# A change to a kernel

A Trainium2 kernel in raw Bass. Each change is traced through the code before it is run; then its result is given, and at the end why.

## The inputs

From the reference program:

~~~python
kernel_name = 'mk_gnn_preln_d2_gnn_r16_6fbc54'
~~~

The reference program's inputs, by name, type and shape:

~~~text
x: float32 [6250, 64]
src: int32 [200000]
dst: int32 [200000]
edge_attr_16: float32 [200000, 16]
L0_gnn_Wl1: float32 [64, 64]
L0_gnn_Wr1: float32 [64, 64]
L0_gnn_a1: float32 [4, 16]
L0_gnn_b1: float32 [64]
L0_gnn_Wl2: float32 [64, 64]
L0_gnn_Wr2: float32 [64, 64]
L0_gnn_a2: float32 [4, 16]
L0_gnn_b2: float32 [64]
L0_gnn_Wl3: float32 [64, 64]
L0_gnn_Wr3: float32 [64, 64]
L0_gnn_a3: float32 [4, 16]
L0_gnn_b3: float32 [64]
L1_gnn_W_edge: float32 [64, 16]
L1_gnn_b_edge: float32 [64]
L1_gnn_W1: float32 [64, 64]
L1_gnn_b1: float32 [64]
L1_gnn_gamma: float32 [64]
L1_gnn_beta: float32 [64]
L1_gnn_W2: float32 [64, 64]
L1_gnn_b2: float32 [64]
~~~

## The kernel

This version passes the check below. Parts that the changes do not touch are left out, as marked.

~~~python
from contextlib import ExitStack
import numpy as np
import concourse.bass as bass
from concourse import mybir
ALU = mybir.AluOpType
ACT = mybir.ActivationFunctionType
AX = mybir.AxisListType
F32 = mybir.dt.float32
BF16 = mybir.dt.bfloat16
F32R = mybir.dt.float32r
I16 = mybir.dt.int16
I32 = mybir.dt.int32
P = 128
N, C, H, O = 6250, 64, 4, 16
E, KE = 200000, 16
LAYERS = 3
G = 16
J = 1568
TURNS = J // G
PAIRS = TURNS // 2
SHARES = ((0, 2), (2, 4))
GE = SHARES[-1][1]
GD = G - GE
EP = P * J
B = 49
NB = P * B
GB = 7
GROUPS = B // GB
EC = GE * P
HOT = GB * EC
PARTS = 2
ROUND = 1.5 * 2.0 ** 23
G1 = G + 1
HO = O + 1
HALF = HO // 2 + 1
V = H * HO
TW = C + H
WW = TW + C
ROW = V + H
SR = 196
SROWS = EP // SR
ZERO_ROW = EP
# ... lines 43 to 46 left out
def build(nc, t):
    with ExitStack() as ctx:
        def sb(name, shape, dt=F32):
            return ctx.enter_context(nc.sbuf_tensor("sb_" + name, shape, dt))
        def sem(name):
            return ctx.enter_context(nc.semaphore(name))
        def two(name):
            return [sem(f"{name}{k}") for k in range(2)]
# ... lines 55 to 62 stand in the diff
        hots = nc.dram_tensor("hots", (TURNS, P, HOT), BF16, kind="Internal").ap()
        marks_runs = marks[0:EP, :].rearrange("(p j) c -> p (j c)", p=P)
        state_runs = state_rows[0:EP, :].rearrange("(p j) c -> p (j c)", p=P)
        agg_runs = agg_rows[0:EP, :].rearrange("(p j) c -> p (j c)", p=P)
# ... lines 67 to 76 left out
        with ExitStack() as early:
            hot_f = [early.enter_context(nc.sbuf_tensor(f"sb_hot_f{k}", [P, max(HOT, B * ROW)], F32)) for k in range(2)]
# ... lines 79 to 84 left out
        node_rows = hot_f[0][:, 0:B * ROW].rearrange("p (b r) -> p b r", b=B)
# ... lines 86 to 91 left out
        at = PARTS * B * TW
# ... lines 93 to 99 left out
        attr = wide[:, at:at + 4 * P].rearrange("p (k e) -> p k e", k=2)
        assert at + 4 * P <= 2 * NB + 256
        ident = sb("ident", [P, P])
        node_no = sb("node_no", [P, B])
# ... lines 104 to 110 stand in the diff
        b_all = sb("b_all", [P, LAYERS * C])
# ... lines 112 to 118 left out
        same = sb("same", [P, TURNS, G1])
        neg = sb("neg", [P, TURNS, G1])
        run_f = sb("run_f", [P, 8])
# ... lines 122 to 128 stand in the diff
        xr_first = sb("xr_first", [P, C])
        fin_s = sb("fin_s", [P, V])
        fin_m = sb("fin_m", [P, HO, H])
        rm = sb("rm", [P, P + 1])
        rs = sb("rs", [P, P + 1])
        rf = sb("rf", [P, P])
# ... lines 135 to 141 stand in the diff
        idx = sb("idx", [P, 2, G], I32)
# ... lines 143 to 150 left out
        lr = sb("lr", [P, G, C])
        e_in = sb("e_in", [P, 2, H, G1])
        m_run = sb("m_run", [P, 2, H, G1])
        wf_arg = sb("wf_arg", [P, 2, H, G])
        v_in = sb("v_in", [P, V, G1])
        v_g = sb("v_g", [P, G, C])
        s_run = sb("s_run", [P, V, G1])
        turn_out = sb("turn_out", [P, 2, G, ROW])
# ... lines 159 to 166 left out
        v_denom = v_turn[:, C:V, :]
# ... lines 168 to 171 left out
        pG = ctx.enter_context(nc.psum_tensor("pG", [P, 4, 512], F32))
        pT, pP = pG[:, 0:2, :], pG[:, 2:4, :]
        pB = ctx.enter_context(nc.psum_tensor("pB", [P, 2048], F32))
        xr = pB[:, 0:C * G].rearrange("p (c g) -> p c g", g=G)
        at = C * G
        f_flat = pB[:, at:at + HALF * H * G1]
        f_half = f_flat.rearrange("p (o h g) -> p o h g", h=H, g=G1)
        at += HALF * H * G1
# ... lines 180 to 185 stand in the diff
        group_sum = sb("group_sum", [C, GROUPS + 1])
        s_x, s_const, s_dst, s_weights = sem("x_in"), sem("constants_in"), sem("dst_in"), sem("weights_in")
        s_zero, s_filled, s_wblk0 = sem("zeros_ready"), sem("tables_zeroed"), sem("w_blk_zeroed")
# ... lines 189 to 209 left out
        s_passed = sem("waits_passed")
# ... lines 211 to 213 left out
        s_args, s_w, s_f, s_v = sem("softmax_args_ready"), sem("w_ready"), sem("f_ready"), sem("sums_inputs_ready")
        s_e_carried = sem("max_carried")
        s_sums, s_out, s_stored = sem("sums_scanned"), sem("turn_out_ready"), two("turn_stored")
        s_turn = sem("dve_turn_steps")
# ... lines 218 to 224 stand in the diff
        s_attr, s_ea, s_ea_used = two("attr_in"), two("ea_ready"), sem("ea_used")
# ... lines 226 to 232 left out
        def chain(eng, signal, base=0):
            count = [0]
            def done(ins):
                count[0] += 1
                ins.then_inc(signal, 1)
# ... lines 238 to 244 stand in the diff
            sp.dma_start(dst_i, t["dst_edges"]).then_inc(s_dst, 16)
# ... lines 246 to 248 left out
            sp.dma_start(ident[:, :], t["identity"]).then_inc(s_const, 16)
# ... lines 250 to 255 stand in the diff
            sp.dma_start(b_all[:, :], t["b_rows"].partition_broadcast(P)).then_inc(s_weights, 16)
# ... lines 257 to 259 left out
            sp.dma_start(be_all[:, :], t["b_edge"].partition_broadcast(P)).then_inc(s_weights, 16)
            sp.dma_start(b2_all[:, :], t["b2"].partition_broadcast(P)).then_inc(s_weights, 16)
# ... lines 262 to 267 left out
            zeros = node_rows.rearrange("p b c -> p (b c)")
            for i in range(4):
                sp.dma_start(marks_runs[:, i * (B * C):(i + 1) * (B * C)], zeros[:, 0:B * C]).then_inc(s_filled, 16)
# ... lines 271 to 273 left out
            sp.dma_start(split_all, splitters.partition_broadcast(P)).then_inc(s_split_in, 16)
            with sp.Fori(4, J * C // (B * C)) as i:
                sp.dma_start(marks_runs[:, bass.ds(i * (B * C), B * C)], zeros[:, 0:B * C]).then_inc(s_filled, 16)
            sp.wait_ge(s_rank, 1)
            sp.dma_start(ranks[0:1].unsqueeze(0), ranks_i[0:1, 1, 0:1]).then_inc(s_rank_out, 16)
# ... lines 279 to 325 left out
            def tables_out(l):
                for g in range(GROUPS):
                    sl = slice(g * GB, (g + 1) * GB)
                    sp.wait_ge(s_xlxr, l * GROUPS + (g + 1))
                    sp.dma_start(xl_table.rearrange("(p b) c -> p b c", p=P)[:, sl, :], XL[:, sl, :]).then_inc(s_tab_l, 16)
                    sp.dma_start(xr_table.rearrange("(p b) c -> p b c", p=P)[:, sl, :], XR[:, sl, :]).then_inc(s_tab_r, 16)
                sp.wait_ge(s_marked, (l + 1) * (16 * B))
                sp.sem_inc(s_passed, 1)
# ... lines 334 to 354 left out
                store_turn(turn, turn, turn % 2)
# ... lines 356 to 361 stand in the diff
                load_hot(k, k)
            with sp.Fori(1, LAYERS) as l:
                tables_out(l)
                sp.wait_ge(s_wide[1], l * TURNS + 1)
                sp.sem_inc(s_passed, 1)
# ... lines 367 to 396 left out
            for g in range(GROUPS):
                sl = slice(g * GB, (g + 1) * GB)
                sp.wait_ge(s_final, g + 1)
                sp.dma_start(result[:, sl, :], XR[:, sl, :]).then_inc(s_result, 16)
            sp.wait_ge(s_result, 16 * GROUPS)
        @block.gpsimd
        def _(pool):
# ... lines 404 to 406 left out
            def scatter(table, index, src):
                return pool.indirect_dma_start(out=table, out_offset=bass.IndirectOffsetOnAxis(ap=index, axis=0),
                                               in_=src, in_offset=None)
            for g in range(GROUPS):
# ... lines 411 to 417 stand in the diff
                pool.wait_ge(s_idx[k], (use + 1) * 16)
                pool.sem_inc(s_passed, 1)
                for j in blocks:
                    gather(xl[:, k, j, :], xl_table, idx[:, k, j:j + 1]).then_inc(s_xl[k], 16)
            with pool.Fori(0, LAYERS) as l:
                for g in range(GROUPS):
                    pool.wait_ge(s_xlxr, l * GROUPS + (g + 1))
                    pool.sem_inc(s_passed, 1)
                    for b in range(g * GB, (g + 1) * GB):
                        scatter(marks, first_edge[:, b:b + 1], XR[:, b, :]).then_inc(s_marked, 16)
                pool.wait_ge(s_tab_r, (l + 1) * (16 * GROUPS))
                pool.wait_ge(s_tab_l, (l + 1) * (16 * GROUPS))
                pool.sem_inc(s_passed, 1)
                gather(xr_first[:, :], xr_table, run_first[:, 0:1]).then_inc(s_xr_first, 16)
                with pool.Fori(0, PAIRS) as i:
                    for k in range(2):
                        turn_gathers(l * PAIRS + i, k, range(GD))
                pool.wait_ge(s_stored[0], (l + 1) * (16 * PAIRS))
# ... lines 436 to 446 stand in the diff
            pool.wait_ge(s_tab_l, 16 * (LAYERS * GROUPS + 1))
            with pool.Fori(0, PAIRS) as i:
                for k in range(2):
                    turn_gathers(i + LAYERS * PAIRS, k, range(GD))
# ... lines 451 to 459 stand in the diff
        def place(psum, i):
            return psum[:, i // 4, (i % 4) * P:(i % 4 + 1) * P]
        def product_place(i):
# ... lines 463 to 469 stand in the diff
            pe.wait_ge(s_weights, 16 * 9)
            pe.wait_ge(s_contT, 3)
            def pe_gather(copied, q, k):
                pe.wait_ge(s_rows[q], copied)
                pe.sem_inc(s_passed, 1)
                if q:
                    pe.wait_ge(s_pg[q - 1], copied + 1)
                    pe.sem_inc(s_passed, 1)
                for a in range(*SHARES[q]):
                    for m in range(GB):
                        for part in range(PARTS):
                            product = pe.matmul(pG[:, a, 0:GB * TW], hot[k][:, m, a * P:(a + 1) * P],
# ... lines 482 to 489 stand in the diff
                    for i in range(GB):
                        product = pe.transpose(place(pT, i)[0:C, :], h[:, g * GB + i, :], ident[:, :])
                    product.then_inc(s_hT, 1)
                    pe.wait_ge(s_hTc, l * GROUPS + (g + 1))
                    pe.wait_ge(s_xlxr, l * GROUPS + g)
                    pe.sem_inc(s_passed, 1)
                    for i in range(GB):
# ... lines 497 to 502 stand in the diff
                    for k in range(2):
                        for q in range(len(SHARES)):
                            pe.wait_ge(s_wide[q], l * TURNS + 2 * i + (k + 1))
                            pe.sem_inc(s_passed, 1)
                            pe_gather(l * TURNS + 2 * i + k, q, k)
                pe.wait_ge(s_fin, l + 1)
                pe.sem_inc(s_passed, 1)
                pe.transpose(pT[0:V, 0, 0:P], fin_s[:, :], ident[:, :])
                pe.transpose(pT[0:V, 0, P:2 * P], fin_m[:].rearrange("p o h -> p (o h)"), ident[:, :]).then_inc(s_finT, 1)
                pe.wait_ge(s_rsc, l + 1)
# ... lines 513 to 520 stand in the diff
            with pe.Fori(0, PAIRS) as i:
                for k in range(2):
                    for q in range(len(SHARES)):
                        pe.wait_ge(s_wide[q], 2 * i + (LAYERS * TURNS + k + 1))
                        pe.sem_inc(s_passed, 1)
# ... lines 526 to 528 left out
                    pe.sem_inc(s_passed, 1)
# ... lines 530 to 533 left out
            pe.wait_ge(s_fin, LAYERS + 1)
            pe.transpose(pT[0:C, 0, 0:P], fin_s[:, 0:C], ident[:, :]).then_inc(s_finT, 1)
# ... lines 536 to 541 stand in the diff
                for i in range(GB):
                    product = pe.transpose(place(pT, i)[0:C, :], h[:, g * GB + i, :], ident[:, :])
# ... lines 544 to 561 left out
        def _(act):
            def copy(out, in_):
                return act.activation(out, in_, ACT.Copy)
# ... lines 565 to 573 stand in the diff
                act.wait_ge(s_sel[q], selected)
                act.wait_ge(s_used[k], used)
                lo, hi = SHARES[q]
                copy(xl[:, k, GD + lo:GD + hi, :], pG[:, lo:hi, 0:TW]).then_inc(s_rows[q], 1)
            def turn_masks(turn, k):
                copy(pick_turn[:, k], pick[:, :, bass.ds(turn * GE, GE)]).then_inc(s_mask, 1)
            def spread_same(scanned, turn):
                act.wait_ge(s_xr, scanned)
                copy(same_c[:, :, 1:G], same[:, bass.ds(turn, 1), 2:G1].to_broadcast([P, C, G - 1])).then_inc(s_same, 1)
            def spread_neg(turn):
                copy(neg_h[:, :, :], neg[:, bass.ds(turn, 1), :].to_broadcast([P, H, G1])).then_inc(s_e_carried, 1)
            def turn_marks(marked, k):
                act.wait_ge(s_mark[k], marked)
                copy(xr[:, :, 1:G], mark[:, k, 1:G, :].rearrange("p g c -> p c g")).then_inc(s_xrin, 1)
            def widen(ready, filled, used, k, q):
                act.wait_ge(ready[k], filled)
                act.sem_inc(s_passed, 1)
                act.wait_ge(s_pg[q], used)
                act.sem_inc(s_passed, 1)
                lo, hi = SHARES[q]
                copy(hot[k][:, :, lo * P:hi * P], staged[k][:, :, lo * P:hi * P]).then_inc(s_wide[q], 1)
# ... lines 595 to 608 left out
                    widen(s_hot_in, (l * PAIRS + i) * 16 - (PAIRS - 2) * 16, used, k, 1)
# ... lines 610 to 618 stand in the diff
                rows = turn_out[:, k].rearrange("p g r -> p (g r)")[:, 0:G * C]
                copy(rows.rearrange("p (g c) -> p g c", g=G), lin_run[:, :, 1:G1].rearrange("p c g -> p g c")).then_inc(s_out, 1)
                act.wait_ge(s_out, all_done)
                act.dma_start(agg_runs[:, bass.ds(turn * (G * C), G * C)], rows).then_inc(s_stored[k], 16)
            def sums_factors():
                act.activation(v_denom, wf_arg[:, 0], ACT.Exp)
                return act.activation(f_half[:, :, :, 1:G1], wf_arg[:, 1].unsqueeze(1).to_broadcast([P, HALF, H, G]), ACT.Exp)
            def sums_carry():
                copy(v_in[:, :, 0:1], s_run[:, :, G:G1])
            def attention_turn(l, i, k, fresh=False, ahead=3):
                use = l * PAIRS + i
# ... lines 630 to 632 left out
                if not last:
                    act.wait_ge(s_added, turn_all + 1)
                    copy(xr_carry[:, :].unsqueeze(2), xr[:, :, G - 1:G]).then_inc(s_xr_carried, 1)
                act.wait_ge(s_args, turn_all + 1)
                act.activation(w_turn, wf_arg[:, 0], ACT.Exp).then_inc(s_w, 1)
                if last:
# ... lines 639 to 644 stand in the diff
                    turn_marks((use + k + 1) * 16, 1 - k)
                    act.wait_ge(s_used[k], use + 1)
                    sums_factors().then_inc(s_f, 1)
                    rows_copied(turn_all + 2, use + k, 0, 1 - k)
                    copy(v_turn[:, 0:C, :].rearrange("p c g -> p g c"), v_g[:].rearrange("p g (h o) -> p g o h", h=H)).then_inc(s_v, 1)
                    copy(e_in[:, 0, :, 0:1], m_run[:, k, :, G:G1])
                    spread_neg(turn + 1)
                    if ahead >= 2:
                        widen_second(l, i, k, fresh)
                        spread_same(turn_all + 2, turn + 2)
# ... lines 655 to 664 stand in the diff
                for g in range(GROUPS):
                    act.wait_ge(s_hT, l * GROUPS + (g + 1))
                    copy(hT[:, 0:4, :], pT[0:C, 0, :].rearrange("p (i q) -> p i q", i=4))
                    copy(hT[:, 4:GB, :], pT[0:C, 1, 0:3 * P].rearrange("p (i q) -> p i q", i=3)).then_inc(s_hTc, 1)
# ... lines 669 to 678 left out
                spread_neg(0)
# ... lines 680 to 686 stand in the diff
                act.wait_ge(s_parts, (l + 1) * GROUPS)
                act.sem_inc(s_passed, 1)
                act.wait_ge(s_tab_l, (l + 1) * (16 * GROUPS))
                act.sem_inc(s_passed, 1)
# ... lines 691 to 711 left out
                act.activation(rt[0:V, :], ra[0:V, 1, :], ACT.Exp).then_inc(s_rexp, 1)
                act.wait_ge(s_marg, l + 1)
                act.activation(mw[:, :, :], mw[:, :, :], ACT.Exp).then_inc(s_mexp, 1)
# ... lines 715 to 719 left out
            def linear_turn(i, k, first=False, last=False):
                use = i + LAYERS * PAIRS
# ... lines 722 to 760 left out
            for g in range(GROUPS):
                sl = slice(g * GB * P, (g + 1) * GB * P)
# ... lines 763 to 766 left out
            for g in range(GROUPS):
                sl = slice(g * GB * P, (g + 1) * GB * P)
                act.activation(zT[:, sl], uT[:, sl], ACT.Relu, bias=bn[:, 8:9], scale=bn[:, 7:8]).then_inc(s_y, 1)
        @block.vector
        def _(dve):
            tt, ts, cp, red = dve.tensor_tensor, dve.tensor_scalar, dve.tensor_copy, dve.tensor_reduce
            def over(ap, n):
                return ap.unsqueeze(len(ap.shape)).to_broadcast(list(ap.shape) + [n])
# ... lines 775 to 789 left out
            dve.memset(node_rows, 0.0).then_inc(s_zero, 1)
# ... lines 791 to 801 left out
            cp(split_s[:, :], dst_i.rearrange("p (k r) -> p k r", r=SR)[:, :, SR - 1]).then_inc(s_split, 1)
# ... lines 803 to 810 left out
            cp(cont_in[:, 0, :], run_f[:, 1:2].to_broadcast([P, P]))
            cp(cont_in[:, 1, :], run_f[:, 2:3].to_broadcast([P, P])).then_inc(s_contT, 1)
            done(tt(split_hit[:, 0:SROWS], dst_i[:, 0:SROWS], run_f[:, 0:1].to_broadcast([P, SROWS]), ALU.is_equal)); last()
            done(red(run_f[:, 4:5], split_hit[:, 0:SROWS], AX.X, ALU.add)); last()
# ... lines 815 to 821 stand in the diff
            cp(run_row[:, :], run_f[:, 4:5])
# ... lines 823 to 831 stand in the diff
            ts(cont_neg[:, :], cont[:, :], -NEG, NEG, ALU.mult, ALU.add).then_inc(s_contT, 1)
            dve.wait_ge(s_src, 32)
            for n_i, tmp, out in ((pe_src, pe_tmp, pe_code), (pe_src_r, src_r_flat, src_r_flat)):
                done(ts(tmp, n_i, 1.0 / GB, -3.0 / GB, ALU.mult, ALU.add)); last()
                done(ts(tmp, tmp, ROUND, None, ALU.add)); last()
                if out is pe_code:
                    ts(out, tmp, -ROUND, None, ALU.add).then_inc(s_code_cut, 1)
# ... lines 839 to 853 left out
            def count_searched(g):
                sl = slice(g * GB, (g + 1) * GB)
# ... lines 856 to 859 left out
            for g in range(GROUPS):
# ... lines 861 to 863 left out
                part = ranks_f[:, 0, g * GB:(g + 1) * GB]
                done(ts(part, part, float(SROWS - 1), None, ALU.min)); last()
                cp(search_row[:, g * GB:(g + 1) * GB], part).then_inc(s_srow, 1)
# ... lines 867 to 870 left out
            done(ts(ranks_f[:, 0, :], ranks_f[:, 0, :], float(SR), None, ALU.mult)); last()
# ... lines 872 to 877 stand in the diff
            done(ts(ranks_f[:, 3, :], ranks_f[:, 0, :], -1.0, float(ZERO_ROW + 1), ALU.mult, ALU.add)); last()
            done(tt(ranks_f[:, 3, :], ranks_f[:, 3, :], ranks_f[:, 2, :], ALU.mult)); last()
# ... lines 880 to 888 left out
            def build_one_hot(built, k, widened=None):
                dve.wait_ge(s_hot_out[k], built * 16)
                dve.sem_inc(s_passed, 1)
# ... lines 892 to 894 left out
                dve.sem_inc(s_passed, 1)
# ... lines 896 to 898 left out
            def select_stage(k, q, stage):
                lo, hi = SHARES[q]
                n = (3, 2, 1)[stage] * TW
                at = (4, 2, 1)[stage] * TW
# ... lines 903 to 916 left out
            def cut_parts(g, base):
                done, last, steps = chain(dve, s_part_steps, base + g * 2)
                src = XL[:, g * GB:(g + 1) * GB, :].rearrange("p b c -> p (b c)")
                sl = slice(g * GB * TW, (g + 1) * GB * TW)
# ... lines 921 to 929 left out
            def scan_xr(turn_all):
# ... lines 931 to 933 left out
                dve.tensor_tensor_scan(xr_flat, same_c[:].rearrange(flat3), xr_flat, 0.0, ALU.mult, ALU.add).then_inc(s_xr, 1)
            def scan_sums(factors, lo, hi):
                return dve.tensor_tensor_scan(s_run[:, lo:hi, :].rearrange(flat3), factors[:, 0:(hi - lo) * G1],
                                              v_in[:, lo:hi, :].rearrange(flat3), 0.0, ALU.mult, ALU.add)
            def linear_sums(turn_all):
                dve.wait_ge(s_out, turn_all)
                scan_sums(same_half, 0, C // 2)
                scan_sums(same_half, C // 2, C).then_inc(s_sums, 1)
            def attention_turn(l, i, k, last=False, build=False):
                use = l * PAIRS + i
# ... lines 944 to 949 left out
                dve.wait_ge(s_xl[k], (use + 1) * (16 * GD))
# ... lines 951 to 958 left out
                                            0.0, ALU.add, ALU.max)); steps_done()
                done(tt(e_in[:, 1, :, 1:G1], m_run[:, k, :, 0:G], neg_h[:, :, 1:G1], ALU.add)); steps_done()
                tt(wf_arg[:], e_in[:, :, :, 1:G1], blocks(m_run[:, k, :, 1:G1], 2), ALU.subtract).then_inc(s_args, 1)
# ... lines 962 to 973 stand in the diff
                    dve.wait_ge(s_mask, turn_all + 2)
                    dve.sem_inc(s_passed, 1)
                    dve.wait_ge(s_pg[0], turn_all + 2)
                    dve.sem_inc(s_passed, 1)
                    select_stage(1 - k, 0, 0).then_inc(s_pick, 1)
                    dve.wait_ge(s_pick, picks + 1)
                    dve.wait_ge(s_w, turn_all + 1)
                    dve.wait_ge(s_v, turn_all)
                    tt(v_g[:].rearrange("p g (h o) -> p g h o", h=H), xl_heads, weights, ALU.mult).then_inc(s_used[k], 1)
# ... lines 983 to 990 left out
                    dve.sem_inc(s_passed, 1)
# ... lines 992 to 994 left out
                    dve.wait_ge(s_v, turn_all + 1)
                    dve.wait_ge(s_out, turn_all)
# ... lines 997 to 1002 left out
                    scan_sums(f_flat, HALF * H + third, V).then_inc(s_sums, 1)
                assert steps[0] == K_TURN, steps[0]
            def attention_layer(l, build):
                for g in range(GROUPS):
                    dve.wait_ge(s_xlxr, l * GROUPS + (g + 1))
                    cut_parts(g, l * (2 * GROUPS))
                ts(a_turn, a_all[:, bass.ds(l * C, C)], 1.0 - SLOPE, None, ALU.mult)
                dve.memset(e_in[:, 0, :, 0:1], NEG)
                dve.memset(v_in[:, :, 0:1], 0.0)
                dve.wait_ge(s_xr_first, (l + 1) * 16)
                cp(xr_carry[:, :], xr_first[:, :]).then_inc(s_start, 1)
                dve.wait_ge(s_start, l + 1)
                dve.sem_inc(s_passed, 1)
                begin_xr(l * TURNS, slice(0, 1), 0, None)
                scan_xr(l * TURNS)
                for q in range(len(SHARES)):
                    select_rows(l * TURNS + 1, l * TURNS + 1, l * (2 * TURNS) + q, 0, q)
                if build:
                    build_one_hot(1, 0, 1)
                with dve.Fori(0, PAIRS - 2) as i:
                    for k in range(2):
                        attention_turn(l, i, k, build=build)
                attention_turn(l, PAIRS - 2, 0, build=build)
                attention_turn(l, PAIRS - 2, 1)
                attention_turn(l, PAIRS - 1, 0)
                attention_turn(l, PAIRS - 1, 1, last=True)
# ... lines 1029 to 1034 stand in the diff
                cp(fin_m[:], blocks(m_run[:, 1, :, G], HO)).then_inc(s_fin, 1)
                last()
# ... lines 1037 to 1040 left out
                tt(ra[0:V, 1, :], pT[0:V, 0, P:2 * P], rm[0:V, 1:P + 1], ALU.subtract).then_inc(s_rarg, 1)
                dve.wait_ge(s_rexp, l + 1)
                done(tt(rt[0:V, :], rt[0:V, :], pT[0:V, 0, 0:P], ALU.mult)); last()
                dve.tensor_tensor_scan(rs[0:V, 1:P + 1], rf[0:V, :], rt[0:V, :], 0.0, ALU.mult, ALU.add).then_inc(s_rsc, 1)
                dve.wait_ge(s_rback, l + 1)
                done(cp(carry_in[:], pP[:, 0, 0:2 * P].rearrange("p (a v) -> p a v", a=2)[:, :, 0:V])); last()
                dve.wait_ge(s_local, (l + 1) * 16)
# ... lines 1048 to 1050 left out
                mw_h = mw[:].rearrange("p a (o h) -> p a o h", h=H)
                tt(mw_h[:, 0], local_m, mm[:], ALU.subtract)
                tt(mw_h[:, 1], carried_m, mm[:], ALU.subtract).then_inc(s_marg, 1)
# ... lines 1054 to 1067 stand in the diff
                            node_rows[:, sl, 0:C].rearrange("p b (o h) -> p b o h", h=H),
                            recip[:, sl, :].unsqueeze(2).to_broadcast([P, GB, O, H]), ALU.mult)); last()
                    done(tt(h[:, sl, :], h[:, sl, :], blocks(b_all[:, bass.ds(l * C, C)], GB), ALU.add)); last()
                    ts(h[:, sl, :], h[:, sl, :], floor_all[:, bass.ds(l, 1)], None, ALU.max).then_inc(s_h, 1)
# ... lines 1072 to 1084 left out
            tt(XL[:, :, 0:C], h[:], blocks(be_all[:, :], B), ALU.add).then_inc(s_gin, 1)
# ... lines 1086 to 1088 left out
            tt(x[:], x[:], blocks(b2_all[:, :], B), ALU.add).then_inc(s_gin, 1)
            dve.memset(s_run[:], 0.0).then_inc(s_gin, 1)
# ... lines 1091 to 1118 left out
            cp(fin_s[:, 0:C], lin_run[:, :, G]).then_inc(s_fin, 1)
            dve.wait_ge(s_finT, LAYERS + 1)
# ... lines 1121 to 1130 stand in the diff
            def node_sum(v3, ready):
# ... lines 1132 to 1138 left out
            ts(bn[:, 2:3], bn[:, 0:1], -1.0 / N, None, ALU.mult).then_inc(s_mean, 1)
            dve.wait_ge(s_mean, 1)
            node_sum(z3, s_sq)
            ts(bn[:, 4:5], bn[:, 0:1], 1.0 / N, EPS, ALU.mult, ALU.add).then_inc(s_bnstd, 1)
# ... lines 1143 to 1147 left out
            for g in range(GROUPS):
                dve.wait_ge(s_o, g + 1)
                for half, (lo, n) in enumerate(((0, 4), (4, 3))):
                    sl = slice(g * GB + lo, g * GB + lo + n)
                    ins = tt(XR[:, sl, :], pT[:, half, 0:n * P].rearrange("p (i q) -> p i q", i=n)[:, :, 0:C], x[:, sl, :], ALU.add)
                ins.then_inc(s_final, 1)
def kernel(**inputs):
# ... lines 1155 to 1169 left out
    data = {
# ... lines 1171 to 1187 left out
        "src_pe_places": np.stack([src.reshape(P, TURNS, G)[:, :, GD + a] for a in range(GE)]).transpose(2, 0, 1).reshape(TURNS, EC),
        "src_pe_edges": src.reshape(P, TURNS, G)[:, :, GD:].reshape(P, TURNS * GE),
# ... lines 1190 to 1196 stand in the diff
    t["out"] = nc.dram_tensor("out", (NB, C), F32, kind="ExternalOutput").ap()
# ... lines 1198 to 1200 left out
~~~

## The check

Each version is built for the chip and then run in the instruction-level simulator with its race detector on. The run must end, and the outputs must be finite and agree with the reference within bounds. A version can fail by a data race, a semaphore race, a deadlock, NaN or inf, wrong values, a read of memory that it has not written, or a refusal by the build. The simulator fills memory that was never written with NaN and refuses most reads of bytes that still belong to an earlier tile.

## Change 1, to the kernel above

~~~diff
--- before.py
+++ after.py
@@ -55,8 +55,8 @@
         xl_table = nc.dram_tensor("xl_table", (NB, TW), F32, kind="Internal").ap()
         xr_table = nc.dram_tensor("xr_table", (NB, C), F32, kind="Internal").ap()
         marks = nc.dram_tensor("marks", (EP + NB, C), F32, kind="Internal").ap()
-        state_rows = nc.dram_tensor("state_rows", (EP + 1 + P, ROW), F32, kind="Internal").ap()
-        agg_rows = nc.dram_tensor("agg_rows", (EP + 1 + P, C), F32, kind="Internal").ap()
+        state_rows = nc.dram_tensor("state_rows", (EP + 1, ROW), F32, kind="Internal").ap()
+        agg_rows = nc.dram_tensor("agg_rows", (EP + 1, C), F32, kind="Internal").ap()
         splitters = nc.dram_tensor("splitters", (SROWS,), I32, kind="Internal").ap()
         ranks = nc.dram_tensor("ranks", (1 + NB,), I32, kind="Internal").ap()
         codes = nc.dram_tensor("codes", (TURNS, EC), I16, kind="Internal").ap()
@@ -104,7 +104,7 @@
         code_no = sb("code_no", [P, GB])
         pick = sb("pick", [P, 3, TURNS * GE])
         pick_turn = sb("pick_turn", [P, 2, 3, GE], I32)
-        run_no = sb("run_no", [P, 2])
+        run_no = sb("run_no", [P, 1])
         w_gat = sb("w_gat", [C, LAYERS, WW])
         wa = sb("wa", [C, LAYERS, C])
         a_all = sb("a_all", [P, LAYERS * C])
@@ -122,7 +122,6 @@
         run_first = sb("run_first", [P, 1], I32)
         run_next = sb("run_next", [P, 1], I32)
         run_row = sb("run_row", [P, 1], I32)
-        mend_row = sb("mend_row", [P, 1], I32)
         cont_in = sb("cont_in", [P, 2, P])
         cont = sb("cont", [P, P])
         cont_neg = sb("cont_neg", [P, P])
@@ -135,7 +134,11 @@
         rt = sb("rt", [P, P])
         ra = sb("ra", [P, 2, P])
         local = sb("local", [P, ROW])
-        mend = sb("mend", [P, ROW])
+        mend = sb("mend", [P, V])
+        lane_no = sb("lane_no", [P, P])
+        fix_part = sb("fix_part", [P, P])
+        fix_block = sb("fix_block", [P, B])
+        fix_mask = sb("fix_mask", [P, B])
         mm = sb("mm", [P, HO, H])
         mw = sb("mw", [P, 2, V])
         carry_in = sb("carry_in", [P, 2, V])
@@ -180,6 +183,8 @@
         w_turn = pB[:, at:at + H * G].rearrange("p (h g) -> p h g", h=H)
         a_turn = pB[:, at + H * G:at + H * G + C]
         pE = pB[:, 0:1024]
+        pF = pB[:, 512:512 + GB * V].rearrange("p (b v) -> p b v", b=GB)
+        spread_mend = [part[:].rearrange("p g c -> p (g c)")[:, 0:GB * V].rearrange("p (b v) -> p b v", b=GB) for part in (s, lr)]
         same_half = pB[:, C * G:C * G + C // 2 * G1]
         hT = xl[0:C, 0].rearrange("p g c -> p (g c)")[:, 0:GB * P].rearrange("p (i q) -> p i q", i=GB)
         bn = sb("bn", [C, 10])
@@ -218,7 +223,9 @@
         s_fin, s_finT = sem("run_ends_ready"), sem("run_ends_turned")
         s_rarg, s_rexp, s_rsc, s_rback = sem("run_args"), sem("run_exps"), sem("run_scans"), sem("run_carries_back")
         s_local, s_marg, s_mexp = sem("local_in"), sem("mend_args"), sem("mend_exps")
-        s_mend, s_mended = sem("mend_ready"), sem("rows_mended")
+        s_fix_map, s_mend = sem("fix_map"), sem("mend_spread")
+        s_fix, s_fixed = sem("fix_product"), sem("node_rows_fixed")
+        s_first_sums = sem("first_sums_scanned")
         s_ends = sem("dve_run_end_steps")
         s_nrow = [sem(f"node_rows_in{g}") for g in range(GROUPS)]
         s_node = sem("dve_node_steps")
@@ -238,7 +245,7 @@
             def last():
                 eng.wait_ge(signal, base + count[0])
             return done, last, count
-        K_TURN, K_ENDS, K_NODE = 5, 11, 4 * GROUPS
+        K_TURN, K_ENDS, K_NODE = 5, 10, 4 * GROUPS
         block = ctx.enter_context(nc.Block())
         @block.sync
         def _(sp):
@@ -250,6 +257,7 @@
             sp.dma_start(node_no[:, :], t["node_no"]).then_inc(s_const, 16)
             sp.dma_start(run_no[:, :], t["run_no"]).then_inc(s_const, 16)
             sp.dma_start(code_no[:, :], t["code_no"]).then_inc(s_const, 16)
+            sp.dma_start(lane_no[:, :], t["lane_no"].partition_broadcast(P)).then_inc(s_const, 16)
             sp.dma_start(w_gat[:, :, 0:C], t["w_left"]).then_inc(s_weights, 16)
             sp.dma_start(w_gat[:, :, TW:WW], t["w_right"]).then_inc(s_weights, 16)
             sp.dma_start(a_all[:, :], t["a_rows"].partition_broadcast(P)).then_inc(s_weights, 16)
@@ -356,6 +364,7 @@
             for k in range(2):
                 attention_loads(TURNS - 2 + k, PAIRS - 1, k, k, True)
                 store_turn(TURNS - 2 + k, TURNS - 2 + k, k)
+            sp.wait_ge(s_local, 16)
             for k in range(2):
                 sp.wait_ge(s_hot_out[k], 16 * PAIRS)
                 sp.wait_ge(s_wide[1], TURNS - 1 + k)
@@ -411,7 +420,7 @@
                 pool.wait_ge(s_srow, g + 1)
                 for b in range(g * GB, (g + 1) * GB):
                     gather(searched_i[:, b, :], t["dst_rows"], search_row[:, b:b + 1]).then_inc(s_searched[g], 16)
-            pool.wait_ge(s_filled, 16 * (4 + J // B))
+            pool.wait_ge(s_filled, 16 * (2 + J // B))
             pool.wait_ge(s_index, 1)
             def turn_gathers(use, k, blocks):
                 pool.wait_ge(s_used[k], use)
@@ -436,11 +445,6 @@
                 pool.wait_ge(s_stored[1], (l + 1) * (16 * PAIRS))
                 pool.sem_inc(s_passed, 1)
                 gather(local[:, :], state_rows, run_row[:, 0:1]).then_inc(s_local, 16)
-                pool.wait_ge(s_mend, l + 1)
-                pool.sem_inc(s_passed, 1)
-                scatter(state_rows, mend_row[:, 0:1], mend[:, :]).then_inc(s_mended, 16)
-                pool.wait_ge(s_mended, (l + 1) * 16)
-                pool.sem_inc(s_passed, 1)
                 for g in range(GROUPS):
                     for b in range(g * GB, (g + 1) * GB):
                         gather(node_rows[:, b, :], state_rows, last_edge[:, b:b + 1]).then_inc(s_nrow[g], 16)
@@ -451,9 +455,6 @@
             pool.wait_ge(s_stored[0], (LAYERS + 1) * (16 * PAIRS))
             pool.wait_ge(s_stored[1], (LAYERS + 1) * (16 * PAIRS))
             gather(local[:, 0:C], agg_rows, run_row[:, 0:1]).then_inc(s_local, 16)
-            pool.wait_ge(s_mend, LAYERS + 1)
-            scatter(agg_rows, mend_row[:, 0:1], mend[:, 0:C]).then_inc(s_mended, 16)
-            pool.wait_ge(s_mended, (LAYERS + 1) * 16)
             for g in range(GROUPS):
                 for b in range(g * GB, (g + 1) * GB):
                     gather(node_rows[:, b, 0:C], agg_rows, last_edge[:, b:b + 1]).then_inc(s_nrow[g], 16)
@@ -463,7 +464,7 @@
             return pG[:, 2 + i // 3, (i % 3) * WW:(i % 3 + 1) * WW] if i < 6 else pB[:, 0:WW]
         @block.tensor
         def _(pe):
-            pe.wait_ge(s_const, 64)
+            pe.wait_ge(s_const, 80)
             pe.wait_ge(s_contT, 1)
             pe.transpose(pT[:, 0, 0:P], cont_in[:, 0, :], ident[:, :])
             pe.transpose(pT[:, 0, P:2 * P], cont_in[:, 1, :], ident[:, :]).then_inc(s_contT, 1)
@@ -482,8 +483,16 @@
                                                 xl_part[part][:, m * GB * TW:(m + 1) * GB * TW],
                                                 start=(m == 0 and part == 0), stop=(m == GB - 1 and part == PARTS - 1))
                 product.then_inc(s_pg[q], 1)
-            def attention_layer(l):
+            def fix_rows(l, g, n=V):
+                pe.wait_ge(s_mend, l * GROUPS + (g + 1))
+                pe.sem_inc(s_passed, 1)
+                pe.wait_ge(s_fixed, l * GROUPS + g)
+                pe.sem_inc(s_passed, 1)
+                pe.matmul(pF[:, :, 0:n], fix_part[:, :], spread_mend[g % 2][:, :, 0:n], start=True, stop=True).then_inc(s_fix, 1)
+            def attention_layer(l, first):
                 for g in range(GROUPS):
+                    if not first:
+                        fix_rows(l - 1, g)
                     pe.wait_ge(s_h, l * GROUPS + (g + 1))
                     pe.wait_ge(s_hTc, l * GROUPS + g)
                     pe.sem_inc(s_passed, 1)
@@ -497,6 +506,9 @@
                         product = pe.matmul(product_place(i), hT[:, i, :], w_gat[:, bass.ds(l, 1), :].rearrange("c a w -> c (a w)"),
                                             start=True, stop=True)
                     product.then_inc(s_pp, 1)
+                if first:
+                    pe.wait_ge(s_fix_map, 1)
+                    pe.matmul(pB[:, 512:512 + B], fix_part[:, :], fix_block[:, :], start=True, stop=True).then_inc(s_fix_map, 1)
                 pe.wait_ge(s_parts, (l + 1) * GROUPS)
                 pe.sem_inc(s_passed, 1)
                 with pe.Fori(0, PAIRS) as i:
@@ -513,8 +525,11 @@
                 pe.sem_inc(s_passed, 1)
                 pe.transpose(pP[:, 0, 0:V], rs[0:V, 0:P], ident[0:V, 0:V])
                 pe.transpose(pP[:, 0, P:P + V], rm[0:V, 0:P], ident[0:V, 0:V]).then_inc(s_rback, 1)
-            with pe.Fori(0, LAYERS) as l:
-                attention_layer(l)
+            attention_layer(0, True)
+            with pe.Fori(1, LAYERS) as l:
+                attention_layer(l, False)
+            for g in range(GROUPS):
+                fix_rows(LAYERS - 1, g)
             pe.wait_ge(s_wblk, 16 * 8)
             pe.wait_ge(s_parts, (LAYERS + 1) * GROUPS)
             pe.sem_inc(s_passed, 1)
@@ -536,6 +551,7 @@
             pe.wait_ge(s_rsc, LAYERS + 1)
             pe.transpose(pP[:, 0, 0:C], rs[0:C, 0:P], ident[0:C, 0:C]).then_inc(s_rback, 1)
             for g in range(GROUPS):
+                fix_rows(LAYERS, g, C)
                 pe.wait_ge(s_z, g + 1)
                 if g:
                     pe.wait_ge(s_zTc, g)
@@ -565,9 +581,7 @@
             act.wait_ge(s_zero, 1)
             zeros = node_rows.rearrange("p b c -> p (b c)")
             for table in (state_rows, agg_rows):
-                width = table.shape[1]
-                act.dma_start(table[ZERO_ROW:ZERO_ROW + 1, :], zeros[0:1, 0:width]).then_inc(s_filled, 16)
-                act.dma_start(table[ZERO_ROW + 1:ZERO_ROW + 1 + P, :], zeros[:, 0:width]).then_inc(s_filled, 16)
+                act.dma_start(table[ZERO_ROW:ZERO_ROW + 1, :], zeros[0:1, 0:table.shape[1]]).then_inc(s_filled, 16)
             act.wait_ge(s_std, 1)
             act.activation(stat[:, 2, :], stat[:, 1, :], ACT.Sqrt).then_inc(s_std, 1)
             def rows_copied(selected, used, q, k):
@@ -610,9 +624,12 @@
             def hand_out_max(stored, k):
                 act.wait_ge(s_stored[k], stored)
                 copy(turn_out[:, k, :, V:ROW], m_run[:, k, :, 1:G1].rearrange("p h g -> p g h"))
-            def hand_out(all_done, k):
+            def hand_out_first(first_done, k):
+                act.wait_ge(s_first_sums, first_done)
+                copy(turn_out[:, k, :, 0:HALF * H], s_run[:, 0:HALF * H, 1:G1].rearrange("p v g -> p g v"))
+            def hand_out(all_done, k, lo=0):
                 act.wait_ge(s_sums, all_done)
-                copy(turn_out[:, k, :, 0:V], s_run[:, :, 1:G1].rearrange("p v g -> p g v")).then_inc(s_out, 1)
+                copy(turn_out[:, k, :, lo:V], s_run[:, lo:V, 1:G1].rearrange("p v g -> p g v")).then_inc(s_out, 1)
             def hand_out_linear(all_done, stored, turn, k):
                 act.wait_ge(s_sums, all_done)
                 act.wait_ge(s_stored[k], stored)
@@ -639,6 +656,8 @@
                     sums_factors().then_inc(s_f, 1)
                     act.wait_ge(s_f, turn_all + 1)
                     act.sem_inc(s_v, 1)
+                    hand_out_max(use * 16, k)
+                    hand_out_first(l + 1, k)
                 else:
                     act.wait_ge(s_xr_carried, l * (TURNS - 1) + turn + 1)
                     act.sem_inc(s_passed, 1)
@@ -655,10 +674,12 @@
                         turn_masks(turn + 2, k)
                     rows_copied(turn_all + 2, use + k, 1, 1 - k)
                 act.wait_ge(s_sums, turn_all + 1)
-                if not last:
+                if last:
+                    hand_out(turn_all + 1, k, HALF * H)
+                else:
                     sums_carry()
-                hand_out_max(use * 16, k)
-                hand_out(turn_all + 1, k)
+                    hand_out_max(use * 16, k)
+                    hand_out(turn_all + 1, k)
                 if ahead >= 3:
                     widen_first(l, i, k, fresh)
             def attention_layer(l, fresh):
@@ -680,7 +701,7 @@
                 turn_masks(0, 0)
                 turn_marks((l * PAIRS + 1) * 16, 0)
                 if fresh:
-                    act.wait_ge(s_filled, 16 * (4 + J // B))
+                    act.wait_ge(s_filled, 16 * (2 + J // B))
                     widen_both(s_hot, 1, 0, 0)
                 else:
                     widen_both(s_hot_in, (l - 1) * (PAIRS * 16) + 16, l * TURNS, 0)
@@ -815,7 +836,7 @@
             rest = J - SROWS
             done(tt(split_hit[:, 0:rest], dst_i[:, SROWS:J], run_f[:, 0:1].to_broadcast([P, rest]), ALU.is_equal)); last()
             done(red(run_f[:, 5:6], split_hit[:, 0:rest], AX.X, ALU.add)); last()
-            dve.wait_ge(s_const, 64)
+            dve.wait_ge(s_const, 80)
             done(tt(run_f[:, 4:5], run_f[:, 4:5], run_f[:, 5:6], ALU.add)); last()
             done(tt(run_f[:, 4:5], run_f[:, 4:5], run_no[:, 0:1], ALU.add)); last()
             done(ts(run_f[:, 4:5], run_f[:, 4:5], -1.0, None, ALU.add)); last()
@@ -823,9 +844,6 @@
             done(tt(run_f[:, 5:6], run_f[:, 0:1], run_f[:, 1:2], ALU.is_equal))
             done(tt(run_f[:, 6:7], run_f[:, 0:1], run_f[:, 3:4], ALU.not_equal)); last()
             done(tt(run_f[:, 5:6], run_f[:, 5:6], run_f[:, 6:7], ALU.mult)); last()
-            done(tt(run_f[:, 6:7], run_f[:, 4:5], run_no[:, 1:2], ALU.subtract)); last()
-            done(tt(run_f[:, 6:7], run_f[:, 6:7], run_f[:, 5:6], ALU.mult)); last()
-            done(tt(mend_row[:, :], run_f[:, 6:7], run_no[:, 1:2], ALU.add)); last()
             dve.wait_ge(s_contT, 2)
             done(cp(cont[:, :], pT[:, 0, 0:P])); last()
             done(tt(cont[:, :], cont[:, :], pT[:, 0, P:2 * P], ALU.is_equal)); last()
@@ -872,6 +890,16 @@
             done(tt(ranks_f[:, 0, :], ranks_f[:, 0, :], ranks_f[:, 1, :], ALU.add)); last()
             cp(ranks_i[:, 1, :], ranks_f[:, 3, :])
             cp(ranks_i[:, 0, :], ranks_f[:, 0, :]).then_inc(s_rank, 1)
+            done(ts(run_f[:, 4:5], run_f[:, 0:1], 1.0 / B, -float(B // 2) / B, ALU.mult, ALU.add)); last()
+            done(ts(run_f[:, 4:5], run_f[:, 4:5], ROUND, None, ALU.add)); last()
+            done(ts(run_f[:, 4:5], run_f[:, 4:5], -ROUND, None, ALU.add)); last()
+            done(ts(run_f[:, 6:7], run_f[:, 4:5], -float(B), None, ALU.mult))
+            done(ts(fix_part[:, :], lane_no[:, :], run_f[:, 4:5], None, ALU.is_equal)); last()
+            done(tt(run_f[:, 6:7], run_f[:, 6:7], run_f[:, 0:1], ALU.add)); last()
+            ts(fix_part[:, :], fix_part[:, :], run_f[:, 5:6], None, ALU.mult)
+            ts(fix_block[:, :], lane_no[:, 0:B], run_f[:, 6:7], None, ALU.is_equal).then_inc(s_fix_map, 1)
+            dve.wait_ge(s_fix_map, 2)
+            cp(fix_mask[:, :], pB[:, 512:512 + B])
             dve.wait_ge(s_rank_in, 16)
             done(cp(ranks_f[:, 1, :], ranks_i[:, 1, :])); last()
             done(tt(ranks_f[:, 2, :], ranks_f[:, 0, :], ranks_f[:, 1, :], ALU.is_equal)); last()
@@ -962,12 +990,14 @@
                 xl_heads = xl[:, k, :, 0:C].rearrange("p g (h o) -> p g h o", h=H)
                 weights = over(w_turn.rearrange("p h g -> p g h"), O)
                 if last:
-                    dve.wait_ge(s_v, turn_all + 1)
+                    dve.wait_ge(s_w, turn_all + 1)
+                    dve.wait_ge(s_v, turn_all)
                     tt(v_heads, xl_heads, weights, ALU.mult).then_inc(s_used[k], 1)
                     dve.wait_ge(s_used[k], use + 1)
                     dve.wait_ge(s_f, turn_all + 1)
+                    dve.wait_ge(s_v, turn_all + 1)
                     dve.wait_ge(s_out, turn_all)
-                    scan_sums(f_flat, 0, HALF * H)
+                    scan_sums(f_flat, 0, HALF * H).then_inc(s_first_sums, 1)
                     scan_sums(f_flat, HALF * H, V).then_inc(s_sums, 1)
                 else:
                     picks = (turn_all + 1) * 4
@@ -1029,6 +1059,19 @@
                 dve.wait_ge(s_sums, (l + 1) * TURNS)
                 dve.sem_inc(s_passed, 1)
                 run_ends(l)
+            def spread(g, n=V):
+                tt(spread_mend[g % 2][:, :, 0:n], mend[:, 0:n].unsqueeze(1).to_broadcast([P, GB, n]),
+                   over(fix_block[:, g * GB:(g + 1) * GB], n), ALU.mult).then_inc(s_mend, 1)
+            def fix_group(l, g, n=V):
+                sl = slice(g * GB, (g + 1) * GB)
+                dve.wait_ge(s_nrow[g], (l + 1) * (16 * GB))
+                dve.sem_inc(s_passed, 1)
+                dve.wait_ge(s_fix, l * GROUPS + (g + 1))
+                dve.sem_inc(s_passed, 1)
+                dve.copy_predicated(node_rows[:, sl, 0:n], over(fix_mask[:, sl].bitcast(I32), n), pF[:, :, 0:n]).then_inc(s_fixed, 1)
+                if g + 2 < GROUPS:
+                    spread(g + 2, n)
+                dve.wait_ge(s_fixed, l * GROUPS + (g + 1))
             def run_ends(l):
                 done, last, steps = chain(dve, s_ends, l * K_ENDS)
                 done(cp(fin_s[:, :], s_run[:, :, G]))
@@ -1054,14 +1097,14 @@
                 dve.wait_ge(s_mexp, l + 1)
                 done(tt(mw[:, 0, :], mw[:, 0, :], local[:, 0:V], ALU.mult))
                 done(tt(mw[:, 1, :], mw[:, 1, :], carry_in[:, 0, :], ALU.mult)); last()
-                done(cp(mend[:, V:ROW], mm[:, 0, :]))
-                done(tt(mend[:, 0:V], mw[:, 0, :], mw[:, 1, :], ALU.add)); last()
-                dve.sem_inc(s_mend, 1)
+                done(tt(mend[:, :], mw[:, 0, :], mw[:, 1, :], ALU.add)); last()
                 assert steps[0] == K_ENDS, steps[0]
+                spread(0)
+                spread(1)
                 done, last, steps = chain(dve, s_node, l * K_NODE)
                 for g in range(GROUPS):
                     sl = slice(g * GB, (g + 1) * GB)
-                    dve.wait_ge(s_nrow[g], (l + 1) * (16 * GB))
+                    fix_group(l, g)
                     done(ts(recip[:, sl, :], node_rows[:, sl, C:V], 1e-16, None, ALU.add)); last()
                     done(dve.reciprocal(recip[:, sl, :], recip[:, sl, :])); last()
                     done(tt(h[:, sl, :].rearrange("p b (h o) -> p b o h", h=H),
@@ -1121,10 +1164,12 @@
             dve.tensor_tensor_scan(rs[0:C, 1:P + 1], cont[0:C, :], pT[0:C, 0, 0:P], 0.0, ALU.mult, ALU.add).then_inc(s_rsc, 1)
             dve.wait_ge(s_rback, LAYERS + 1)
             dve.wait_ge(s_local, (LAYERS + 1) * 16)
-            tt(mend[:, 0:C], local[:, 0:C], pP[:, 0, 0:C], ALU.add).then_inc(s_mend, 1)
+            done(tt(mend[:, 0:C], local[:, 0:C], pP[:, 0, 0:C], ALU.add)); last()
+            spread(0, C)
+            spread(1, C)
             for g in range(GROUPS):
                 sl = slice(g * GB, (g + 1) * GB)
-                dve.wait_ge(s_nrow[g], (LAYERS + 1) * (16 * GB))
+                fix_group(LAYERS, g, C)
                 tt(h[:, sl, :], h[:, sl, :], node_rows[:, sl, 0:C], ALU.add).then_inc(s_z, 1)
             u3 = uT.rearrange("c (b q) -> c b q", b=B)
             z3 = zT.rearrange("c (b q) -> c b q", b=B)
@@ -1190,7 +1235,8 @@
         "code_no": np.arange(P * GB, dtype=np.float32).reshape(P, GB),
         "identity": np.eye(P, dtype=np.float32),
         "node_no": np.arange(NB, dtype=np.float32).reshape(P, B),
-        "run_no": np.stack([np.arange(P, dtype=np.float32) * J, np.arange(P, dtype=np.float32) + (EP + 1)], axis=1),
+        "run_no": (np.arange(P, dtype=np.float32) * J).reshape(P, 1),
+        "lane_no": np.arange(P, dtype=np.float32),
     }
     data = {k: np.ascontiguousarray(v) for k, v in data.items()}
     t = {k: nc.dram_tensor(k, v.shape, mybir.dt.from_np(v.dtype), kind="ExternalInput").ap() for k, v in data.items()}
~~~

### Trace

1. Hunks in the diff's order.
   - DRAM: `state_rows` and `agg_rows` lose 128 dump rows.
   - SBUF: `run_no` is [P, 1], `mend_row` goes, `mend` is [P, V]. `lane_no`, `fix_part`, `fix_block` and `fix_mask` are new.
   - PSUM: `pF = pB[:, 512:988]`, with `spread_mend` laid over `s` and `lr`.
   - Semaphores: `s_mended` goes. `s_fix_map`, `s_fix`, `s_fixed` and `s_first_sums` come, `s_mend` now counts per group, and K_ENDS goes 11 to 10.
   - SP: one `lane_no` load and `sp.wait_ge(s_local, 16)`.
   - Pool: the scatters and their waits go, and the `s_filled` total drops.
   - PE: `s_const` 80, `fix_rows`, the `s_fix_map` matmul, and layer 0 peeled.
   - ACT: one fill per table, `hand_out_first`, and the last turn reordered.
   - DVE: fix-map setup, the last turn's waits, `spread`, `fix_group`, the linear tail.
   - Host: `run_no`, `lane_no`.

2. Counts. `s_const` gains one DMA, 64 to 80, at both printed waits. `s_filled`: SP gives 4 + 28 = 32 = J // B, ACT now 2, total 34, which is `2 + J // B`. K_ENDS loses exactly `done(cp(mend[:, V:ROW]...))`. These agree.

3. Does the index map name the right node? `run_f[:, 4:5]` becomes round(n/49 - 24/49). For n = 48 this is round(24/49) = 0; for n = 49, round(25/49) = 1. That is floor(n/49). `run_f[:, 6:7]` is n - 49*part, and `fix_block` marks that column. `fix_part` is multiplied by the old mend flag `run_f[:, 5:6]`, which no printed line overwrites in between. The product gives `mend` at (part, block), the place `node_rows` uses. Values agree with the old scatter, and columns V to ROW are not read by the printed node code.

4. Fix map handshake: DVE takes `s_fix_map` to 1 after both maps, PE waits 1, multiplies into `pB[:, 512:561]` and takes it to 2, and DVE waits 2 before `cp(fix_mask...)`. The PE matmul follows the layer 0 projections, which need `s_h`. The DVE lines that raise `s_h` for layer 0 are left out, so a cycle cannot be shown. ACT's later write of `xr` into that bank waits for `s_mark`. The marks need `first_edge`, which depends on ranks handled after the `fix_mask` copy.

5. Group loop by hand, layer 0. `spread(0)` and `spread(1)` take `s_mend` to 2. PE's `fix_rows(0, 0)` waits `s_mend` 1 and `s_fixed` 0, then `s_fix` = 1. DVE waits `s_nrow[0]` 112 and `s_fix` 1, copies, and `s_fixed` = 1. `spread(2)` then rewrites buffer 0, whose reader has finished because `s_fix` reached 1. Middle, g = 3: PE waits `s_mend` 4 and `s_fixed` 3. Last, g = 6: `s_mend` 7 and `s_fixed` 6, with no further spread. Layer 1 starts at base 7. Counts close. PE's projections between groups need only `s_h` of the same group, raised after that group's fix.

6. Is `pF` legal and free? 512 + 7*68 = 988, so it lies in bank 1 of `pB`. `product_place(6)` is columns 0 to 131, bank 0. ACT's next write to `xr` (banks 0 and 1) follows its waits on all seven `s_hT`, each after `s_h`, hence after the fixes. The matmul moving operand is 476 columns, or 448 in the linear tail. The predicate is an I32 view of fp32 1.0 or 0.0. No conflict here.

7. Pool now gathers `node_rows` without waiting for `s_mend`. `node_rows` lies over `hot_f[0]`. The waits on both `s_stored` totals stand before it; those stores follow `s_out`, `s_sums` and thus the gather matmuls. The unmended row is replaced in SBUF. The `sp.wait_ge(s_local, 16)` comes after SP's last printed store, so it does not block that gather.

8. The last turn. ACT: `act.activation(w_turn, wf_arg[:, 0], ACT.Exp).then_inc(s_w, 1)`, then under `if last:` straight into `sums_factors().then_inc(s_f, 1)`, then `act.wait_ge(s_f, ...)`, `act.sem_inc(s_v, 1)`. DVE before: `dve.wait_ge(s_v, turn_all + 1)` and only then the `v_heads` product. DVE after: `s_w >= turn_all + 1` and `s_v >= turn_all`.

9. Does the earlier start let DVE and ACT meet in PSUM? `v_heads` reads `weights`, a view of `w_turn`. Places in `pB`: C*G = 1024; `f_flat` is 9*4*17 = 612 columns, 1024 to 1635; `w_turn` is 1636 to 1699. A bank is 512 fp32, so bank 3 holds columns 1536 to 2047. `pG` fills exactly four banks and `pB` is another four, so the boundaries fall there. `f_half` at o = 8 starts at 1568, and part of o = 7 is also past 1536. Thus `f_half` and `w_turn` share bank 3, on all 128 partitions.

10. Order on that pair. `sums_factors` first writes `v_denom`, then `f_half`. Once `s_w` rises, DVE may read `w_turn`; ACT has no wait between `s_w` and the `f_half` write. The `s_v >= turn_all` wait names the previous turn. `s_f` is waited by DVE only after the product. The ordinary turn has `act.wait_ge(s_used[k], use + 1)` before `sums_factors()`, which keeps the same pair apart; the last branch has no such line. Formerly the `s_v` value of this turn, raised after `s_f`, served. The Trainium skill's PSUM page states that ScalarE and VectorE touching one bank and quadrant together raise a collision, even at disjoint columns. So this pair is left unordered once per layer.

11. The rest of the turn: `hand_out_first` waits `s_first_sums` and reads `s_run` rows 0 to 35 while DVE scans rows 36 to 67, which are disjoint. `hand_out_max` waits `s_stored[k]` before `turn_out` is written. `s_first_sums` counts one per layer, matching l + 1. These hold.

12. Weighing: counts, fix map and group loop close on the printed lines. The bank 3 pair, ACT writing `f_half` against DVE reading `w_turn`, is ordered by nothing printed and appears at the end of layer 0, before any fix product. The forecast is a data race of the bank-conflict kind. The remaining doubt is whether the detector judges by bank or by bytes, since the columns themselves are disjoint.

Verdict before the run: it fails with a data race (chance of passing: 23 in 100).

### Result

The version failed with a data race.

~~~text
PsumBankConflict: PSUM bank conflict (core 0): DVE READ(pB) and the earlier Activation WRITE(pB) both use PSUM bank 7, partitions 0-31, and nothing orders them: the earlier instruction is Activation instruction #1720 and engine DVE is only synchronized with Activation instructions through #1718.
Prior Instruction I-2866 : ACT Activation out=[dt.float32@pB_set+1025:[[2048, 128], [17, 36], [1, 16]]] in=[dt.float32@sb_wf_arg_set+64:[[128, 128], [0, 9], [1, 64]], 0, 1, 0] func=ActivationFunctionType.Exp  update:S[f_ready]++1
Current Instruction I-4463 : DVE TensorTensor wait:S[sums_inputs_ready]>=97 out=[dt.float32@sb_v_in_set+1:[[1156, 128], [1, 16], [17, 4], [68, 16]]] in=[dt.float32@sb_xl_set+1088:[[2176, 128], [68, 16], [1, 64]], dt.float32@pB_set+1636:[[2048, 128], [1, 16], [16, 4], [0, 16]]] op=AluOpType.mult  update:S[xl_used1]++1
~~~

## Trying a fix

Step 10 found this. PSUM bank 7 is bank 3 of `pB`: ACT #1720 writes `f_half`, while DVE reads `w_turn` at column 1636, synchronized only through #1718. Its `s_v` wait of 97 names the previous turn. ACT needs the ordinary turn's `s_used[k]` wait.

~~~diff
--- before.py
+++ after.py
@@ -654,4 +654,5 @@
                 act.activation(w_turn, wf_arg[:, 0], ACT.Exp).then_inc(s_w, 1)
                 if last:
+                    act.wait_ge(s_used[k], use + 1)
                     sums_factors().then_inc(s_f, 1)
                     act.wait_ge(s_f, turn_all + 1)
~~~

The product raises `s_used[k]` to `use + 1` on completion, so the `f_half` write now follows the `w_turn` read. That product needs `s_w` and the previous `s_v`, neither raised after the new wait, so no cycle forms and no count changes. The race ended the run before any fix product; a bank 5 conflict between `pF` and left-out users of `pE` is the main remaining risk, likely small on the printed order. Chance of passing: 77 in 100.

The patched version passed the check.

The run confirms that `act.wait_ge(s_used[k], use + 1)` closes the conflict and that none of the change's other hunks fails the check; no run tested them singly, and the patched version was not run on a chip. The patch cures the fault. It gives up the overlap of the product with both activations of `sums_factors()`, though the first writes `v_denom` in SBUF; a wait placed between the two would hold back `f_half` alone.

## Why change 1 failed

Two engines in one PSUM bank and quadrant at once collide, disjoint columns included; the rule is on the Trainium skill's PSUM page. Before the change, this turn's `s_v`, raised after `s_f`, kept the product behind both activations. On a chip the result can be wrong: by that page, colliding reads mostly return wrong data with status 1004, if the two overlap.

The trace in hindsight. The forecast was right, by the real cause. Steps 9 and 10 decided it.

Step 5 is false in "need only `s_h` of the same group": the printed code between the groups also waits for `s_hTc` and `s_xlxr`. The verdict did not rest on it.

Step 12's doubt, bank or bytes, is settled: between two engines the checker judges PSUM by bank and quadrant, not by bytes.

Step 4 rested on left-out lines for `first_edge` and layer 0's `s_h`. The pass of the patched version, which keeps the fix map and group loop, shows that neither stops the simulator.

To carry over. When a wait is loosened so that one engine may start sooner, list every PSUM access, read or write, that another engine may still make after the new signal, and compare banks and quadrants with the first engine's operands, not just columns.
